# A change to a kernel

A Trainium2 kernel in raw Bass. Each change is traced through the code before it is run; then its result is given, and at the end why.

## The inputs

From the reference program:

~~~python
kernel_name = 'mk_flamingo_gated_d4_seqx_r4_9e7516'
~~~

The reference program's inputs, by name, type and shape:

~~~text
x: float32 [8, 112, 1024]
ctx_4096: float32 [8, 375, 1024]
g_xattn: float32 [4]
g_ffn: float32 [4]
L0_xattn_Wq: float32 [1536, 1024]
L0_xattn_Wk: float32 [384, 1024]
L0_xattn_Wv: float32 [384, 1024]
L0_xattn_Wo: float32 [1024, 1536]
L0_ffn_qweight: int8 [1024, 1024]
L0_ffn_wparams: float32 [1024]
L0_ffn_bias: float32 [1024]
L1_xattn_Wq: float32 [1024, 1024]
L1_xattn_bq: float32 [1024]
L1_xattn_Wk: float32 [1024, 1024]
L1_xattn_bk: float32 [1024]
L1_ffn_Wq: float32 [64, 1024]
L1_ffn_Wr: float32 [48, 64]
L1_ffn_aux_keys: float32 [256, 64]
L1_ffn_aux_values: float32 [256, 1024]
L1_ffn_Wvd: float32 [64, 1024]
L1_ffn_Wvu: float32 [1024, 64]
L1_ffn_Wu1: float32 [256, 1024]
L1_ffn_bu1: float32 [256]
L1_ffn_Wu2: float32 [1, 256]
L1_ffn_bu2: float32 [1]
L1_ffn_gate_w1: float32 []
L1_ffn_gate_bias: float32 []
L1_ffn_log_rel: float32 [256]
L2_xattn_Wq: float32 [1024, 1024]
L2_xattn_Wk: float32 [1024, 256]
L2_xattn_Wv: float32 [1024, 256]
L2_xattn_Wo: float32 [1024, 1024]
L2_ffn_w_gate_up: float32 [8192, 1024]
L2_ffn_w_down: float32 [1024, 4096]
L3_xattn_affine_w: float32 [16]
L3_xattn_affine_b: float32 [1]
L3_ffn_gate_w: float32 [8, 1024]
L3_ffn_lora_A: float32 [8, 64, 1024]
L3_ffn_lora_B: float32 [8, 1024, 64]
~~~

## The kernel

This version passes the check below. Parts that the changes do not touch are left out, as marked.

~~~python
from contextlib import ExitStack
import concourse.bass as bass
from concourse import mybir
F32 = mybir.dt.float32
BF16 = mybir.dt.bfloat16
FP8 = mybir.dt.float8e4
I8 = mybir.dt.int8
U32 = mybir.dt.uint32
ALU = mybir.AluOpType
ACT = mybir.ActivationFunctionType
AX = mybir.AxisListType.X
B, Q, D = 8, 112, 1024
CTX = 375
P = 128
KC = D // P
PAIRS = B // 2
TILES = B * Q // P
CT = 125
CTILES = CTX // CT
# ... lines 20 to 25 left out
        self.full = [ctx.enter_context(nc.semaphore(f"bank_full{k}")) for k in range(8)]
        self.free = [ctx.enter_context(nc.semaphore(f"bank_free{k}")) for k in range(8)]
        self.used = [0] * 8
class Turns:
    def __init__(self, banks, order, rounds):
        self.banks, self.at, self.per = banks, {}, [0] * 8
        for name, k in order:
            self.at[name] = (k, self.per[k])
            self.per[k] += 1
        self.start = list(banks.used)
        for k in range(8):
            banks.used[k] += rounds * self.per[k]
    def tile(self, name):
        return self.banks.tile[self.at[name][0]]
    def full(self, name):
        return self.banks.full[self.at[name][0]]
    def free(self, name):
        return self.banks.free[self.at[name][0]]
    def count(self, name, turn):
        k, n = self.at[name]
        return turn * self.per[k] + (self.start[k] + n + 1)
class Scope:
# ... lines 48 to 51 left out
    def sb(self, name, shape, dt=F32):
        return self.ctx.enter_context(self.nc.sbuf_tensor(f"{self.stage}_{name}", shape, dt))
    def sem(self, name):
        self.sems.append(self.nc.alloc_semaphore(f"{self.stage}_{name}"))
        return self.sems[-1]
# ... lines 57 to 60 left out
class Early:
    def __init__(self, nc, ctx, stage, weights):
        self.weights = weights
        self.sb = {n: ctx.enter_context(nc.sbuf_tensor(f"{stage}_{n}", shape, F32)) for n, (shape, _) in weights.items()}
        self.loaded = {n: [nc.alloc_semaphore(f"{stage}_{n}{i}_loaded") for i in range(len(source))] if isinstance(source, list)
                       else nc.alloc_semaphore(f"{stage}_{n}_loaded") for n, (_, source) in weights.items()}
# ... lines 67 to 75 left out
class MemoryRows:
    def __init__(self, nc, ctx, early, A):
        self.x, self.x_loaded = [early.sb["x"][:, b] for b in range(2)], early.loaded["x"]
# ... lines 79 to 83 left out
        self.var_ready, self.std_ready, self.z_ready = (nc.alloc_semaphore(f"mem_{n}") for n in ("var_ready", "std_ready", "z_ready"))
# ... lines 85 to 87 left out
        self.A = A
# ... lines 89 to 92 left out
    def statistics(self, dve, b):
        dve.wait_ge(self.x_loaded[b], 16)
# ... lines 95 to 98 left out
    def variances(self, dve, first, last):
        dve.drain()
        dve.tensor_scalar(self.std[:, first:last], self.mv[:, first:last, 1], EPS, None, ALU.add).then_inc(self.var_ready, 1)
# ... lines 102 to 120 left out
class Front:
    AHEAD = TILES - 1
    PIECES = 4
    def __init__(self, nc, ctx, A, x_in):
        DK, DQ = 384, 1536
        def sb(name, shape, dt=F32):
            return ctx.enter_context(nc.sbuf_tensor(f"front_{name}", shape, dt, side="right"))
        pair, wide, cT, self.last = sb("wkv", [P, 2 * KC * DK]), sb("wq", [P, KC * DQ]), sb("cT", [P, KC * CTX]), sb("x", [P, D])
        self.first = {"z": sb("z", [Q, D])[:], "cT": cT[:].rearrange("p (k n) -> p k n", k=KC),
                      "wv": pair[:, KC * DK:2 * KC * DK].rearrange("p (k n) -> p k n", k=KC)}
        self.wk, self.wq = pair[:, 0:KC * DK].rearrange("p (k n) -> p k n", k=KC), wide[:].rearrange("p (k n) -> p k n", k=KC)
# ... lines 132 to 142 left out
        self.loaded = {n: nc.alloc_semaphore(f"front_{n}_loaded") for n in self.first}
        self.x_loaded = [nc.alloc_semaphore(f"front_x_loaded{t}") for t in range(self.AHEAD)]
        self.w_loaded = [nc.alloc_semaphore(f"front_w_loaded{i}") for i in range(self.PIECES)]
        self.rows_loaded, self.rows_scaled, self.w_cast, self.var_ready, self.std_ready, self.shift_ready, self.z_ready, self.q_ready = (
            nc.alloc_semaphore(f"front_{n}") for n in (
                "rows_loaded", "rows_scaled", "w_cast", "var_ready", "std_ready", "shift_ready", "z_ready", "q_ready"))
        self.sems = list(self.loaded.values()) + self.x_loaded + self.w_loaded + [
# ... lines 150 to 153 left out
    def load_weights(self, eng, qweightT, wparams, bias):
# ... lines 155 to 158 left out
        eng.dma_start(self.wp, rows(wparams, P)).then_inc(self.rows_loaded, 16)
        eng.dma_start(self.bi, rows(bias, P)).then_inc(self.rows_loaded, 16)
# ... lines 161 to 168 left out
    def statistics(self, dve, t):
# ... lines 170 to 174 left out
        dve.tensor_scalar(self.std[:, t, :], self.mv[:, t, 1:2], EPS, None, ALU.add).then_inc(self.var_ready, 1)
# ... lines 176 to 185 left out
    def normal(self, act, t):
        act.wait_ge(self.shift_ready, t + 1)
        if t < self.AHEAD:
            act.wait_ge(self.x_loaded[t], 16)
        if t >= 2:
            act.wait_ge(self.q_ready, t - 1)
        act.activation(self.z[:, t % 2, :], self.x[t], ACT.Identity, bias=self.shift[:, t, :], scale=self.rstd[:, t, :]).then_inc(self.z_ready, 1)
    def quantised(self, dve, t):
# ... lines 194 to 203 left out
        dve.tensor_scalar(self.q[:, t, :], z, MAGIC, QMAX, ALU.subtract, ALU.min).then_inc(self.q_ready, 1)
        dve.drain()
class GatherBuffers:
    def __init__(self, nc, ctx, numbers, A):
        self.numbers, self.A = numbers, A
        self.whole = ctx.enter_context(nc.sbuf_tensor("gather_whole", [P, 16, 4096], FP8))
        flat = self.whole[:].rearrange("p u n -> p (u n)")
        self.spread = flat[:, 0:32768].bitcast(BF16).rearrange("p (c n) -> p c n", c=4)
        self.aT = flat[:, 32768:49152].bitcast(F32).rearrange("p (k n) -> p k n", k=KC)
        self.bT = flat[:, 49152:65536].bitcast(F32).rearrange("p (k n) -> p k n", k=4)
        self.part = [ctx.enter_context(nc.sbuf_tensor(f"gather_part{i}", [P, 2, 63], BF16)) for i in range(3)]
# ... lines 215 to 218 left out
    def load_spread(self, eng, b, c, loaded, spread):
        for w, r0, n in ((0, 0, 114), (1, 114, 9)):
            eng.dma_start(spread[r0:r0 + n, c, :], self.numbers[b, w, 32 * c:32 * (c + 1), :].rearrange("r c -> (r c)")
                          .rearrange("(a n) -> a n", a=1).broadcast_to([n, 4 * D])).then_inc(loaded, 16)
    def made_table(self, dve, bank, s, consts):
# ... lines 224 to 233 left out
        dve.tensor_tensor(self.part[2][0:CH, s], self.rest[0:CH], self.part[1][0:CH, s], ALU.subtract)
# ... lines 235 to 239 left out
class Consts:
    def __init__(self, nc, ctx):
        s = Scope(nc, ctx, "const")
        self.ident = s.sb("ident", [P, P])
        self.identb = s.sb("identb", [P, P], BF16)
        self.gates = s.sb("gates", [P, 8])
def rows(v, n):
    return v.rearrange("(a d) -> a d", a=1).broadcast_to([n, v.shape[0]])
# ... lines 248 to 251 left out
def setup(nc, C, banks, g_xattn, g_ffn, masks, first):
    with ExitStack() as ctx:
# ... lines 254 to 257 left out
        def _(sp):
            first.load(sp, "z")
            sp.dma_start(C.ident[:], masks["ident"]).then_inc(loaded, 16)
            sp.dma_start(C.gates[:, 0:4], rows(g_xattn, P)).then_inc(loaded, 16)
            sp.dma_start(C.gates[:, 4:8], rows(g_ffn, P)).then_inc(loaded, 16)
            first.load(sp, "cT")
# ... lines 264 to 271 left out
        def _(dve):
            dve.wait_ge(loaded, 48)
            dve.tensor_copy(C.identb[:], C.ident[:])
        @block.tensor
        def _(pe):
            for k in range(8):
                pe.sem_inc(banks.free[k], 1)
def stream_x(sp, x, x_in, x_out, x_loaded, x_done, x_stored):
    for s in range(2):
        sp.dma_start(x[:, s, :], x_in[s]).then_inc(x_loaded[s], 16)
    def store(b, p, s):
        sp.wait_ge(x_done, b + 1)
        sp.dma_start(x_out[b], x[:, s, :]).then_inc(x_stored[s], 16)
        sp.wait_ge(x_stored[s], p * 16 + 16)
    with sp.Fori(0, PAIRS - 1) as p:
        for s in range(2):
            store(p * 2 + s, p, s)
            sp.dma_start(x[:, s, :], x_in[p * 2 + (s + 2)]).then_inc(x_loaded[s], 16)
    for s in range(2):
        store(B - 2 + s, PAIRS - 1, s)
def every_pair(eng, pair):
# ... lines 293 to 305 stand in the diff
        for s in range(2):
            sp.wait_ge(x_done, p * 2 + (s + 1))
            sp.dma_start(x_out[p * 2 + s], x[:, s, :]).then_inc(x_stored[s], 16)
            sp.wait_ge(x_stored[s], p * 16 + 16)
            if not last:
                sp.dma_start(x[:, s, :], x_in[p * 2 + (s + 2)]).then_inc(x_loaded[s], 16)
    every_pair(sp, pair)
class Norm:
    def __init__(self, s, n, rows=Q, name="ln"):
        self.stats = s.sb(f"{name}_stats", [rows, n, 2, 6])
        rest = s.sb(f"{name}_mv", [rows, 4 * n])
# ... lines 317 to 320 left out
    def statistics(self, dve, x, i):
# ... lines 322 to 326 left out
        dve.tensor_scalar(self.std[:, i, :], self.mv[:, i, 1:2], EPS, None, ALU.add).then_inc(self.var_ready, 1)
# ... lines 328 to 330 left out
    def in_place(self, dve, z, z_loaded, p, z_ready):
        for s in range(2):
            dve.wait_ge(z_loaded[s], p * 16 + 16)
            self.statistics(dve, z[:, s, :], s)
        for s in range(2):
            self.scale(dve, z[:, s, :], z[:, s, :], s, p * 2 + s).then_inc(z_ready, 1)
    def scale(self, dve, x, z, i, b):
# ... lines 338 to 340 left out
        return dve.tensor_scalar(z, x, self.mv[:, i, 0:1], self.rstd[:, i, :], ALU.subtract, ALU.mult)
class Nearest:
    def __init__(self, s, tiles, slots, ranks, A, spare=None):
        self.tiles, self.slots, self.ranks, self.A = tiles, slots, ranks, A
# ... lines 345 to 356 left out
    def load(self, sp, b, slot):
        sp.wait_ge(self.xy_free, b + 1)
        sp.dma_start(self.xy[:, slot], self.A["planes"][b].rearrange("(a n) -> a n", a=1).broadcast_to([P, 2 * D])
# ... lines 360 to 408 left out
def quantised_ffn(nc, C, banks, x_out, front, ahead):
    x_out = token_tiles(x_out)
    with ExitStack() as ctx:
        s_ = Scope(nc, ctx, "qffn")
        s_.sems += front.sems
        x, q, w, wp, bi, ascale = front.x, front.q, front.w, front.wp, front.bi, front.ascale
        qT = s_.sb("qT", [P, 2, KC, P], BF16)
        qT_ready, bias_added, x_done, x_stored = (s_.sem(n) for n in ("qT_ready", "bias_added", "x_done", "x_stored"))
# ... lines 417 to 420 left out
        def _(sp):
            ahead.load(sp, "wq", "wk")
            for b in range(TILES):
                sp.wait_ge(x_done, b + 1)
                sp.dma_start(x_out[b], x[b]).then_inc(x_stored, 16)
                if b == 1:
                    sp.wait_ge(x_stored, 32)
                    ahead.load(sp, "z")
            sp.wait_ge(x_stored, 16 * TILES)
        @block.vector
        def _(dve):
            def finished(b):
# ... lines 433 to 444 left out
                dve.drain().then_inc(x_done, 1)
# ... lines 446 to 454 left out
        def _(pe):
# ... lines 456 to 465 left out
            for b in range(TILES):
# ... lines 467 to 472 left out
                for k in range(KC):
                    for n in range(2):
                        t = ("y", b, n)
                        mm = pe.matmul(turns.tile(t)[0:P, :], qT[:, b % 2, k, :], w[:, k, n * 512:(n + 1) * 512],
# ... lines 477 to 480 left out
        def _(act):
            def turned(b):
# ... lines 483 to 487 left out
                act.copy(qT[:, b % 2, :, :], o[:, 0:KC * P].rearrange("p (k q) -> p k q", k=KC)).then_inc(turns.free(t), 1)
# ... lines 489 to 496 left out
        def _(pool):
            pool.wait_ge(front.rows_scaled, 2)
            pool.wait_ge(front.q_ready, TILES - 1)
            for b in range(TILES):
                pool.wait_ge(front.z_ready, b + 1)
                pool.tensor_tensor(x[b], x[b], bi, ALU.add).then_inc(bias_added, 1)
def turn_rows(pe, C, turns, src, name, s, p, n=2, rows=Q):
    for h in range(n):
        t = (name, s, h)
        pe.wait_ge(turns.free(t), turns.count(t, p))
        for k in range(4):
            c = (4 * h + k) * P
            mm = pe.transpose(turns.tile(t)[:, k * rows:(k + 1) * rows], src[:, c:c + P], C.ident[0:rows, 0:rows])
        mm.then_inc(turns.full(t), 1)
def copy_turned(act, turns, dst, name, s, p, ready, n=2, rows=Q):
    for h in range(n):
        t = (name, s, h)
        act.wait_ge(turns.full(t), turns.count(t, p))
        act.activation(dst[:, 4 * h:4 * h + 4, :], turns.tile(t)[:, 0:4 * rows].rearrange("p (k q) -> p k q", k=4),
# ... lines 516 to 525 left out
def plain_attention(nc, C, banks, gate, x_in, x_out, A, nearest, early, ahead, rise):
    SCALE = float(D) ** -0.5
    with ExitStack() as ctx:
        s_ = Scope(nc, ctx, "plain")
        s_.sems += early.sems
        wq, wk = early.sb["wq"], early.sb["wk"]
        bq, bk = s_.sb("bq", [P, KC]), s_.sb("bk", [P, KC])
        x, z = s_.sb("x", [Q, 2, D]), early.sb["z"]
        zT, qT, tT = (s_.sb(n, [P, 2, KC, Q]) for n in ("zT", "qT", "tT"))
# ... lines 535 to 541 stand in the diff
        x_loaded = [s_.sem(f"x_loaded{i}") for i in range(2)]
        x_stored = [s_.sem(f"x_stored{i}") for i in range(2)]
        z_loaded = early.loaded["z"]
        ctx_loaded = [s_.sem(f"ctx_loaded{i}") for i in range(2)]
        ctx_free = [s_.sem(f"ctx_free{i}") for i in range(2)]
# ... lines 547 to 557 stand in the diff
        @block.sync
        def _(sp):
            def ahead_loads():
# ... lines 561 to 571 stand in the diff
                for s in range(2):
                    pool.wait_ge(ctx_free[s], p + 1)
                    pool.dma_start(cT[:, s], A["ctxT"][p * 2 + s].rearrange("(k p) n -> p k n", p=P)).then_inc(ctx_loaded[s], 16)
                    pool.dma_start(cN[:, s], A["ctx_4096"][p * 2 + s].rearrange("(t p) n -> p t n", p=CT)).then_inc(ctx_loaded[s], 16)
        @block.tensor
        def _(pe):
            pe.wait_ge(wq_loaded, 16)
# ... lines 579 to 584 stand in the diff
                    for i in range(4):
                        t = (name, i)
                        pe.wait_ge(now.free(t), now.count(t, turn))
                        for c in range(2):
                            for k in range(KC):
                                if ready and (i, c) == (0, 0) and k % 2 == 0:
                                    pe.wait_ge(ready, p * 4 + (k // 2 + 1))
                                mm = pe.matmul(now.tile(t)[:, c * 2 * Q:(c + 1) * 2 * Q], w[:, k, (2 * i + c) * P:(2 * i + c + 1) * P],
                                               src[:, :, k, :], start=(k == 0), stop=(k == KC - 1))
# ... lines 594 to 601 stand in the diff
                    pe.wait_ge(tT_ready, p * 4 + 4)
# ... lines 603 to 612 stand in the diff
                        for n in range(2):
                            pe.wait_ge(z_ready, p * 2 + (n + 3))
                            turn_rows(pe, C, turns, z[:, n], "zT", n, p)
                    t = ("pT", s, 0)
                    pe.wait_ge(probs_ready, p * 2 + (s + 1))
                    pe.wait_ge(now.free(t), now.count(t, turn))
                    for k in range(CTILES):
                        mm = pe.transpose(now.tile(t)[0:CT, k * Q:(k + 1) * Q], pr[:, s, k * CT:(k + 1) * CT], C.ident[0:Q, 0:Q])
                    mm.then_inc(now.full(t), 1)
                for s in range(2):
                    pe.wait_ge(pT_ready, p * 2 + (s + 1))
                    for h in range(2):
                        t = ("o", s, h)
                        pe.wait_ge(now.free(t), now.count(t, turn))
                        for k in range(CTILES):
# ... lines 628 to 634 stand in the diff
                norm.root(act, s, s)
            for s in range(2):
                copy_turned(act, first, zT[:, s], "zT", s, 0, zT_ready)
            act.wait_ge(b_loaded, 32)
            def pair(p, last):
                now, turn = (final, 0) if last else (turns, p)
                def next_rows(s, h):
# ... lines 642 to 645 left out
                    if h == 1:
                        act.drain().then_inc(zT_ready, 1)
                for i in range(4):
                    if i < 3:
                        points.squares(act, p * 2, 0, i, i % 2)
                    t = ("qT", i)
                    act.wait_ge(now.full(t), now.count(t, turn))
                    for c in range(2):
                        k = 2 * i + c
                        op = act.activation(qT[:, :, k, :], now.tile(t)[:, c * 2 * Q:(c + 1) * 2 * Q].rearrange("p (s q) -> p s q", s=2),
                                            ACT.Identity, bias=bq[:, k:k + 1])
                    op.then_inc(now.free(t), 1)
# ... lines 658 to 664 left out
                for i in range(4):
                    if i < 3:
                        points.squares(act, p * 2 + 1, 1, i, (3 + i) % 2)
                    t = ("tT", i)
                    act.wait_ge(now.full(t), now.count(t, turn))
                    for s in range(2):
                        op = act.activation(tT[:, s, 2 * i:2 * i + 2, :],
                                            now.tile(t)[:, 0:4 * Q].rearrange("p (c s q) -> p s c q", c=2, s=2)[:, s], ACT.Copy)
                    op.then_inc(now.free(t), 1)
                    act.drain().then_inc(tT_ready, 1)
                for s in range(2):
                    t = ("S", s, 0)
                    act.wait_ge(max_ready, p * 2 + (s + 1))
                    act.activation(pr[:, s, :], now.tile(t)[0:Q, 0:CTX], ACT.Exp, bias=nmax[:, s, :], scale=SCALE,
                                   accum_out=rsum[:, s, :])
                    act.drain().then_inc(now.free(t), 1)
# ... lines 681 to 687 left out
                points.store(act, p * 2 + 1)
            every_pair(act, pair)
            points.stored(act)
        @block.vector
        def _(dve):
            for s in range(2):
# ... lines 694 to 699 stand in the diff
                    points.begin(dve, p * 2 + s, s, p)
# ... lines 701 to 708 stand in the diff
                        rise.variances(dve, 0, 2)
                if last:
                    rise.coefficients(dve, 0, 2, 1, C.gates[0:P, 5:6])
                    for b in range(2):
                        rise.normal(dve, b)
                    dve.drain()
                    for b in range(2):
                        rise.grown(dve, b)
# ... lines 717 to 728 stand in the diff
                    dve.reciprocal(coef[:, s, :], rsum[:, s, :])
                    dve.wait_ge(now.full(t), now.count(t, turn))
                    dve.tensor_copy(pT[:, s, :, :], now.tile(t)[0:CT, 0:CTILES * Q].rearrange("p (k q) -> p k q", q=Q))\
                       .then_inc(now.free(t), 1)
                    dve.drain().then_inc(pT_ready, 1)
                    dve.tensor_scalar(coef[:, s, :], coef[:, s, :], C.gates[0:Q, gate:gate + 1], None, ALU.mult)
                dve.drain()
                for s in range(2):
                    dve.wait_ge(x_loaded[s], p * 16 + 16)
                    for h in range(2):
                        t = ("o", s, h)
                        c = slice(h * 512, (h + 1) * 512)
                        dve.wait_ge(now.full(t), now.count(t, turn))
                        dve.scalar_tensor_tensor(out=x[:, s, c], in0=now.tile(t)[0:Q, :], scalar=coef[:, s, :],
# ... lines 743 to 749 stand in the diff
    GROUPS = (TILES + 1) // 2
    x_in, x_out = token_tiles(x_in), token_tiles(x_out)
    def size(p):
        return min(2, TILES - 2 * p)
    with ExitStack() as ctx:
        s_ = Scope(nc, ctx, "mem")
# ... lines 756 to 774 left out
        nmax, rsum, coef, learned, unsure, keep = (
            s_.sb(n, [P, 2]) for n in ("nmax", "rsum", "coef", "learned", "unsure", "keep"))
# ... lines 777 to 779 left out
        rise.x_loaded = rise.x_loaded + [s_.sem(f"x_loaded{b}") for b in range(2, TILES)]
        x_loaded = rise.x_loaded
# ... lines 782 to 786 left out
        zT_ready, query_ready, hid_ready, rq_ready, learned_ready, un_ready, gate_ready = (
            s_.sem(n) for n in ("zT_ready", "query_ready", "hid_ready", "rq_ready", "learned_ready", "un_ready", "gate_ready"))
        max_ready, w_ready, wT_ready, v_ready, x_done, x_stored = (
            s_.sem(n) for n in ("max_ready", "w_ready", "wT_ready", "v_ready", "x_done", "x_stored"))
# ... lines 791 to 800 left out
        turns = Turns(banks, order, 1)
        small = [(bu2, rows(A["L1_ffn_bu2"], P)), (gw1, rows(A["L1_ffn_gate_w1"], P)), (gbias, rows(A["L1_ffn_gate_bias"], P)),
                 (rel, rows(A["L1_ffn_log_rel"], P))]
        keys = [(wrT, A["L1_ffn_WrT"]), (keysT, A["L1_ffn_aux_keysT"]), (wu2, A["L1_ffn_Wu2"])]
# ... lines 805 to 807 left out
        def _(sp):
            def load(b):
                sp.dma_start(x[b], x_in[b]).then_inc(x_loaded[b], 16)
# ... lines 811 to 820 left out
            for b in range(TILES):
                sp.wait_ge(x_done, b + 1)
                sp.dma_start(x_out[b], x[b]).then_inc(x_stored, 16)
            sp.wait_ge(x_stored, 16 * TILES)
# ... lines 825 to 829 left out
        def _(pe):
# ... lines 831 to 841 left out
            def query(p):
# ... lines 843 to 847 left out
                pe.wait_ge(zT_ready, p * 2 + size(p))
# ... lines 849 to 862 left out
            def routing_keys():
                pe.wait_ge(key_loaded, 16 * len(keys))
# ... lines 865 to 1123 left out
def latent_attention(nc, C, banks, gate, x_in, x_out, A, nearest, front, next_gate):
    H, KV, HD = 16, 4, 96
    G = H // KV
    S = CTX + Q
    DK, DQ = KV * HD, H * HD
    OC = DQ // P
    QS = OC // 2
    SCALE = float(HD) ** -0.5
    KT = [(k * CT, CT) for k in range(CTILES)] + [(CTX, Q)]
    x_tiles, y_tiles = token_tiles(x_in), token_tiles(x_out)
    with ExitStack() as ctx:
        s_ = Scope(nc, ctx, "latent")
        wk, wv = front.wk, front.first["wv"]
        wq, wo = front.wq, s_.sb("wo", [P, OC, D])
        x, z = front.last, front.first["z"]
        cT, zT = front.first["cT"], s_.sb("zT", [P, KC, 2, Q])
        kT, kL, v = s_.sb("kT", [HD, KV, S]), s_.sb("kL", [HD, KV, Q]), s_.sb("v", [P, 4, DK])
        wide = s_.sb("wide", [P, 2 * D])
        qT = [wide[0:HD, 0:H * Q].rearrange("p (h q) -> p h q", h=H), s_.sb("qT", [HD, H, Q])[:]]
        pr, pT = s_.sb("probs", [Q, 3, S]), s_.sb("probsT", [P, 2, 4, 2, Q])
        oT = s_.sb("oT", [P, 2, OC, P])
        nmax, rsum = s_.sb("nmax", [Q, H]), s_.sb("rsum", [Q, H])
        points = Nearest(s_, [0, 1, 2, 3, 4], 1, nearest, A, wide[:].rearrange("p (c n) -> p c n", c=2))
        norm = Norm(s_, 1)
        wk_loaded, wq_loaded, wo_loaded = (s_.sem(n) for n in ("wk_loaded", "wq_loaded", "wo_loaded"))
        x_loaded, x_stored = (s_.sem(n) for n in ("x_loaded", "x_stored"))
        wv_loaded, z_loaded, ctx_loaded = (front.loaded[n] for n in ("wv", "z", "cT"))
        z_ready, zT_ready, v_ready, kT_ready, qT_ready = (
            s_.sem(n) for n in ("z_ready", "zT_ready", "v_ready", "kT_ready", "qT_ready"))
        max_ready, exp_ready, sum_ready, probs_ready, pT_ready, half_done, oT_ready, x_done = (
            s_.sem(n) for n in ("max_ready", "exp_ready", "sum_ready", "probs_ready", "pT_ready", "half_done", "oT_ready", "x_done"))
# ... lines 1155 to 1217 left out
        def _(pe):
# ... lines 1219 to 1233 left out
            def keys(b, tiles):
# ... lines 1235 to 1327 left out
        def _(act):
# ... lines 1329 to 1338 left out
            def keys(b, i):
# ... lines 1340 to 1383 left out
            for b in range(B):
# ... lines 1385 to 1418 left out
                for h in range(H):
# ... lines 1420 to 1423 left out
                    act.activation(pr[:, h % 3, :], turns.tile(t)[0:Q, 0:S], ACT.Exp, bias=nmax[:, h:h + 1],
                                   accum_out=rsum[:, h:h + 1]).then_inc(turns.free(t), 1)
# ... lines 1426 to 1516 left out
def grouped_attention(nc, C, banks, gate, x_in, x_out, A, wall, scales, codes, early, nearest, numbers, spare):
    HD, QUADS = 32, 8
    DKV = 256
    SCALE = float(HD) ** -0.5
    N, UNITS = B * QUADS, 3 * B
    x_in, x_out = token_tiles(x_in), token_tiles(x_out)
# ... lines 1523 to 1546 left out
    with ExitStack() as ctx:
        s_ = Scope(nc, ctx, "grouped")
        s_.sems += early.sems
        wk, wv, wq, wo = (early.sb[n] for n in ("wk", "wv", "wq", "wo"))
        x, z = spare["x"], s_.sb("z", [P, D])
        q = z
        zT, qT, oT = s_.sb("zT", [P, KC, P]), s_.sb("qT", [P, 3, KC, Q]), s_.sb("oT", [P, 3, KC, P])
        cT = [early.sb["ctx0"], s_.sb("ctx1", [P, KC, CTX])]
        kT, v = s_.sb("kT", [P, 2, 2, CTX]), s_.sb("v", [CT, 2, CTILES, DKV])
        pr, pT = s_.sb("probs", [Q, 2, 4, CTX]), s_.sb("probsT", [CT, CTILES, 4, Q])
        nmax, rsum = s_.sb("nmax", [Q, 2, 4]), s_.sb("rsum", [Q, 2, 4])
# ... lines 1558 to 1560 left out
        scale, rscale, part = s_.sb("scale", [P, 4, 4]), s_.sb("rscale", [P, 2, 4]), s_.sb("part", [P, 4])
# ... lines 1562 to 1571 left out
        x_loaded = [s_.sem(f"x_loaded{i}") for i in range(2)]
        x_stored = [s_.sem(f"x_stored{i}") for i in range(2)]
        ctx_loaded = [s_.sem(f"ctx_loaded{i}") for i in range(2)]
        z_loaded = s_.sem("z_loaded")
        z_ready, zT_ready, k_ready, v_ready, q_ready, qT_ready = (
            s_.sem(n) for n in ("z_ready", "zT_ready", "k_ready", "v_ready", "q_ready", "qT_ready"))
        max_ready, exp_ready, sum_ready, probs_ready, pT_ready, last_ready, oT_ready, x_done = (
            s_.sem(n) for n in ("max_ready", "exp_ready", "sum_ready", "probs_ready", "pT_ready", "last_ready", "oT_ready", "x_done"))
# ... lines 1580 to 1782 left out
        def _(act):
# ... lines 1784 to 1818 left out
            def exponents(g):
                i = g % 2
                for j in range(4):
                    t = ("S", g, j)
                    act.wait_ge(max_ready, 4 * g + j + 1)
                    act.activation(pr[:, i, j, :], turns.tile(t)[0:Q, 0:CTX], ACT.Exp, bias=nmax[:, i, j:j + 1],
                                   accum_out=rsum[:, i, j:j + 1]).then_inc(turns.free(t), 1)
# ... lines 1826 to 1992 left out
def hadamard_ffn(nc, C, banks, gate, x_in, x_out, A, scales, codes, gather, early):
    F, NF, STEPS = 4096, 32, 8
    LAST = (TILES - 1) % 2
    G = NF // STEPS
    x_in, x_out = token_tiles(x_in), token_tiles(x_out)
    with ExitStack() as ctx:
        s_ = Scope(nc, ctx, "ffn")
# ... lines 2000 to 2007 left out
        qT, hqT = s_.sb("qT", [P, KC, P], BF16), s_.sb("hqT", [P, NF, P], BF16)
# ... lines 2009 to 2014 left out
        sgu_loaded, wd_loaded, sdb_ready, z_loaded = (s_.sem(n) for n in ("sgu_loaded", "wd_loaded", "sdb_ready", "z_loaded"))
        gu_loaded = [s_.sem(f"gu_loaded{i}") for i in range(4)]
        passed = s_.sem("passed")
        x_loaded = [s_.sem(f"x_loaded{i}") for i in range(2)]
        x_stored = [s_.sem(f"x_stored{i}") for i in range(2)]
        q_ready, qT_ready, gs_ready, sl_ready, us_ready, h_ready = (
            s_.sem(n) for n in ("q_ready", "qT_ready", "gs_ready", "sl_ready", "us_ready", "h_ready"))
        ha_ready, ha_free, hq_ready, hqT_ready, x_done = (
# ... lines 2023 to 2076 left out
        def _(pe):
# ... lines 2078 to 2133 left out
            def spread(b):
# ... lines 2135 to 2185 left out
        def _(act):
# ... lines 2187 to 2195 left out
            def gate_and_up(b, quantise):
                for j in range(STEPS):
# ... lines 2198 to 2209 left out
                    for i in range(G):
                        f = G * j + i
                        op = act.activation(us[:, j % 2, i, :], ahead.tile(t)[:, i * P:(i + 1) * P], ACT.Copy,
                                            scale=sgu[:, 8 + f // 4, f % 4:f % 4 + 1])
# ... lines 2214 to 2218 left out
            for i in range(2):
                t = ("sd", i)
                act.wait_ge(prep.full(t), prep.count(t, 0))
                act.activation(sdb[:, i * 512:(i + 1) * 512], prep.tile(t)[0:P, :], ACT.Copy,
                               scale=C.gates[0:P, gate:gate + 1]).then_inc(prep.free(t), 1)
# ... lines 2224 to 2420 left out
def gather_experts(nc, C, banks, gate, gate_ffn, x_in, x_out, A, gather, early):
# ... lines 2422 to 2428 left out
    with ExitStack() as ctx:
        s_ = Scope(nc, ctx, "points")
# ... lines 2431 to 2435 left out
        count = consts[:, 8:9]
# ... lines 2437 to 2439 left out
        spread, onehot = [gather.spread, s_.sb("spread", [P, 4, 4 * D], BF16)], s_.sb("onehot", [P, 3, D], BF16)
# ... lines 2441 to 2448 left out
        nmax, both = s_.sb("nmax", [Q, 1]), s_.sb("both", [Q, 1])
        h, hT = s_.sb("h", [Q, RE]), s_.sb("hT", [P, RE // P, Q])
        numbered = s_.sem("numbered")
        x_loaded = [early.loaded["x0"]] + [s_.sem(f"x_loaded{b}") for b in range(1, B)]
        spread_loaded = [[s_.sem(f"spread_loaded{i}{c}") for c in range(4)] for i in range(2)]
        back_loaded = [s_.sem(f"back_loaded{i}") for i in range(2)]
        flat_ready, flat_stored, x_stored = (s_.sem(n) for n in ("flat_ready", "flat_stored", "x_stored"))
        shift_ready, z_ready, table_ready, onehot_ready, val_ready = (
            s_.sem(n) for n in ("shift_ready", "z_ready", "table_ready", "onehot_ready", "val_ready"))
        zm_ready, zT_ready, max_ready, prob_ready, h_ready, hT_ready, x_done = (
# ... lines 2459 to 2581 left out
        def _(act):
# ... lines 2583 to 2597 left out
            def scaled(out, src, i, n, ready):
                act.wait_ge(shift_ready, n + 1)
                act.activation(out, src, ACT.Identity, bias=shift[:, i, :], scale=norm.rstd[:, i, :]).then_inc(ready, 1)
            def experts(m, t):
# ... lines 2602 to 2608 left out
                if t == 9:
                    act.wait_ge(max_ready, m + 1)
                    act.activation(prob[:], turns.tile(("gate", m))[0:Q, 0:NE], ACT.Exp, bias=nmax[:]).then_inc(turns.free(("gate", m)), 1)
# ... lines 2612 to 2614 left out
                if t == 21:
                    act.wait_ge(x_done, m + 1)
                    act.dma_start(x_out[m], x[m]).then_inc(x_stored, 16)
            for b in (1, 2):
                act.dma_start(x[b], x_in[b]).then_inc(x_loaded[b], 16)
            for u in range(ROUNDS):
                b, k = u // K, u % K
                if k == 0 and b + 3 < B:
                    act.dma_start(x[b + 3], x_in[b + 3]).then_inc(x_loaded[b + 3], 16)
# ... lines 2624 to 2633 left out
            act.wait_ge(x_stored, 16 * B)
        @block.vector
        def _(dve):
# ... lines 2637 to 2657 left out
            def kept(u):
# ... lines 2659 to 2664 left out
                dve.tensor_reduce(val[:, k].rearrange("p r t -> p t r"), turns.tile(t)[:, 0:KC * RA].rearrange("p (t r a) -> p t r a", t=KC, r=R),
                                  AX, ALU.max).then_inc(turns.free(t), 1)
# ... lines 2667 to 2699 left out
            def experts(m, t):
# ... lines 2701 to 2705 left out
                if t == 8:
                    g = ("gate", m)
                    dve.wait_ge(turns.full(g), turns.count(g, 0))
                    dve.tensor_reduce(nmax[:], turns.tile(g)[0:Q, 0:NE], AX, ALU.max, negate=True).then_inc(max_ready, 1)
                if t == 10:
                    weighed(m)
                if t == 11:
                    g = ("h", m)
                    dve.wait_ge(turns.full(g), turns.count(g, 0))
                    dve.tensor_tensor(h[:].rearrange("q (e r) -> q e r", e=NE), turns.tile(g)[0:Q, :].rearrange("q (e r) -> q e r", e=NE),
                                      w8[:].unsqueeze(2).broadcast_to([Q, NE, RANK]), ALU.mult).then_inc(turns.free(g), 1)
                    dve.drain().then_inc(h_ready, 1)
                if t in (18, 20):
# ... lines 2719 to 2721 left out
                    dve.tensor_tensor(x[m][:, c], turns.tile(g)[0:Q, :], x[m][:, c], ALU.add).then_inc(turns.free(g), 1)
                    if t == 20:
                        dve.drain().then_inc(x_done, 1)
# ... lines 2725 to 2729 left out
            for u in range(ROUNDS):
# ... lines 2731 to 2735 left out
                if k == 2 and b + 1 < B:
                    dve.wait_ge(x_loaded[b + 1], 16)
# ... lines 2738 to 2746 left out
NAMES = ["x", "ctx_4096", "g_xattn", "g_ffn", "L0_xattn_Wq", "L0_xattn_Wk", "L0_xattn_Wv", "L0_xattn_Wo",
         "L0_ffn_qweight", "L0_ffn_wparams", "L0_ffn_bias", "L1_xattn_Wq", "L1_xattn_bq", "L1_xattn_Wk",
         "L1_xattn_bk", "L1_ffn_Wq", "L1_ffn_Wr", "L1_ffn_aux_keys", "L1_ffn_aux_values", "L1_ffn_Wvd",
# ... lines 2750 to 2753 left out
def layout(a):
# ... lines 2755 to 2769 left out
    out["L2_weights"] = np.concatenate([gu, out.pop("L2_ffn_w_down").reshape(8, P, 4 * D)])
    out["planes"] = a["ctx_4096"][:, 0:2].reshape(B, 2 * D)
    out["points"] = a["ctx_4096"][:, 0:2].reshape(B, 2, KC, P).transpose(0, 3, 1, 2)
    order = [16 * (m // 4) + 4 * j + m % 4 for m in range(8) for j in range(4)]
    out["L2_xattn_Wq"] = a["L2_xattn_Wq"].reshape(D, 32, 32)[:, order].reshape(D, D)
# ... lines 2775 to 2780 stand in the diff
        out[name] = a[name].reshape(1)
    h = np.ones((1, 1), np.float32)
    while len(h) < P:
        h = np.block([[h, h], [h, -h]]).astype(np.float32)
    out["ident"] = np.eye(P, dtype=np.float32)
# ... lines 2786 to 2796 left out
def program(nc, A, x_in, x_out):
    with ExitStack() as ctx:
        banks = Banks(nc, ctx)
        C = Consts(nc, ctx)
        def dram(name, shape, dt=F32):
# ... lines 2802 to 2807 left out
        x = [x_in] + [dram(f"x_{n}", (B, Q, D)) for n in range(1, 7)]
        with ExitStack() as shared:
            front = Front(nc, shared, A, x_in)
            setup(nc, C, banks, A["g_xattn"], A["g_ffn"], A, front)
            latent_attention(nc, C, banks, 0, x[0], x[1], A, idx, front, 4)
            one, two, three = ExitStack(), ExitStack(), ExitStack()
            mem = early(one, "mem", {"x": ([P, 2, D], [token_tiles(x[3])[t] for t in range(2)])}, wu1T="L1_ffn_Wu1T")
            plain = early(two, "plain", {"z": ([Q, 2, D], [x[2][b] for b in range(2)])}, wq="L1_xattn_WqT", wk="L1_xattn_Wk")
            quantised_ffn(nc, C, banks, x[2], front, plain)
        rise = MemoryRows(nc, three, mem, A)
        plain_attention(nc, C, banks, 1, x[2], x[3], A, idx, plain, mem, rise)
        two.close()
        with one:
            with ExitStack() as two:
                grouped = early(two, "grouped", {"ctx0": ([P, KC, CTX], A["ctxT"][0].rearrange("(k p) n -> p k n", p=P))},
                                wk="L2_xattn_Wk", wv="L2_xattn_Wv", wq="L2_xattn_Wq", wo="L2_xattn_Wo")
                memory_ffn(nc, C, banks, 5, x[3], x[4], A, mem, rise, grouped)
                three.close()
                grouped_attention(nc, C, banks, 2, x[4], x[5], A, A["L2_weights"], scales, codes, grouped, idx, numbers, mem.sb)
        with ExitStack() as two:
# ... lines 2828 to 2830 left out
            hadamard_ffn(nc, C, banks, 6, x[5], x[6], A, scales, codes, gather, points)
            gather_experts(nc, C, banks, 3, 7, x[6], x_out, A, gather, points)
def kernel(**inputs):
# ... lines 2834 to 2838 left out
    A = {n: nc.dram_tensor(n, v.shape, mybir.dt.from_np(v.dtype), kind="ExternalInput").ap() for n, v in arrays.items()}
# ... lines 2840 to 2842 left out
~~~

## The check

Each version is built for the chip and then run in the instruction-level simulator with its race detector on. The run must end, and the outputs must be finite and agree with the reference within bounds. A version can fail by a data race, a semaphore race, a deadlock, NaN or inf, wrong values, a read of memory that it has not written, or a refusal by the build. The simulator fills memory that was never written with NaN and refuses most reads of bytes that still belong to an earlier tile.

## Change 1, to the kernel above

~~~diff
--- before.py
+++ after.py
@@ -293,13 +293,14 @@
     with eng.Fori(0, PAIRS - 1) as p:
         pair(p, False)
     pair(PAIRS - 1, True)
-def stream_ahead(sp, x, z, x_in, x_out, x_loaded, z_loaded, x_done, x_stored, z_used, at_last):
+def stream_ahead(sp, x, z, x_in, x_out, x_loaded, z_loaded, x_done, x_stored, z_used, at_last, z_summed):
     for s in range(2):
         sp.dma_start(x[:, s, :], x_in[s]).then_inc(x_loaded[s], 16)
     def pair(p, last):
         if not last:
             for s in range(2):
                 sp.wait_ge(*z_used(s, p))
+                sp.wait_ge(*z_summed(s, p))
                 sp.dma_start(z[:, s, :], x_in[p * 2 + (s + 2)]).then_inc(z_loaded[s], 16)
         else:
             at_last()
@@ -535,7 +536,10 @@
         cT, cN = s_.sb("ctxT", [P, 2, KC, CTX]), s_.sb("ctx", [CT, 2, CTILES, D])
         pr, pT = s_.sb("probs", [Q, 2, CTX]), s_.sb("probsT", [CT, 2, CTILES, Q])
         nmax, rsum, coef = (s_.sb(n, [Q, 2, 1]) for n in ("nmax", "rsum", "coef"))
-        qbk, total = s_.sb("qbk", [Q, 2, 1]), s_.sb("total", [Q, 2, 1])
+        qbk, total = s_.sb("qbk", [Q, 2, 2, 1]), s_.sb("total", [Q, 2, 1])
+        spread_keys, key_products = s_.sb("spread_keys", [Q, D]), s_.sb("key_products", [P, KC + 2])
+        flat_t, flat_p = tT[:].rearrange("p s k q -> p (s k q)"), pr[:].rearrange("q s n -> q (s n)")
+        key_row, row_product, z_product = flat_t[:, 0:D], flat_t[:, D:D + D // 2].bitcast(BF16), flat_p[:, 0:D // 2].bitcast(BF16)
         points = Nearest(s_, [5, 6, 7], 2, nearest, A)
         norm = Norm(s_, 2)
         wq_loaded, wk_loaded, b_loaded = early.loaded["wq"], early.loaded["wk"], s_.sem("b_loaded")
@@ -547,11 +551,13 @@
         z_ready, zT_ready, qT_ready, tT_ready = (s_.sem(n) for n in ("z_ready", "zT_ready", "qT_ready", "tT_ready"))
         max_ready, probs_ready, pT_ready, x_done = (
             s_.sem(n) for n in ("max_ready", "probs_ready", "pT_ready", "x_done"))
+        key_row_loaded, products_ready, qbk_ready = (s_.sem(n) for n in ("key_row_loaded", "products_ready", "qbk_ready"))
         rows_turned = [(("zT", s, h), 4 * s + h) for s in range(2) for h in range(2)]
         scored = [(("qT", i), (2, 3, 6, 7)[i]) for i in range(4)] + [(("tT", i), (0, 1, 4, 5)[i]) for i in range(4)]
         scored += [((st, s, 0), 4 * s + b0) for st, b0 in (("S", 2), ("pT", 3)) for s in range(2)]
         result = [(("o", s, h), 4 * s + h) for s in range(2) for h in range(2)]
         first = Turns(banks, rows_turned, 1)
+        spread = Turns(banks, [(("keys", i), (0, 1, 4)[i]) for i in range(3)], 1)
         turns = Turns(banks, scored + rows_turned + result, PAIRS - 1)
         final = Turns(banks, scored + result, 1)
         block = ctx.enter_context(nc.Block())
@@ -561,11 +567,12 @@
                 ahead.load(sp)
                 rise.load(sp)
             stream_ahead(sp, x, z, x_in, x_out, x_loaded, z_loaded, x_done, x_stored,
-                         lambda s, p: (zT_ready, p * 2 + (s + 1)), ahead_loads)
+                         lambda s, p: (zT_ready, p * 2 + (s + 1)), ahead_loads, lambda s, p: (qbk_ready, p * 2 + (s + 1)))
         @block.gpsimd
         def _(pool):
             pool.dma_start(bq[:], A["L1_xattn_bq"]).then_inc(b_loaded, 16)
             pool.dma_start(bk[:], A["L1_xattn_bk"]).then_inc(b_loaded, 16)
+            pool.dma_start(key_row, rows(A["L1_xattn_bk_row"], P)).then_inc(key_row_loaded, 16)
             with pool.Fori(0, PAIRS) as p:
                 for s in range(2):
                     points.load(pool, p * 2 + s, s)
@@ -579,6 +586,16 @@
             for s in range(2):
                 pe.wait_ge(z_ready, s + 1)
                 turn_rows(pe, C, first, z[:, s], "zT", s, 0)
+            def keys_spread():
+                pe.wait_ge(products_ready, 1)
+                for i in range(3):
+                    t = ("keys", i)
+                    pe.wait_ge(spread.free(t), spread.count(t, 0))
+                    for j in range(4 if i < 2 else 1):
+                        k = 4 * i + j
+                        mm = pe.matmul(spread.tile(t)[0:Q, j * P:(j + 1) * P], key_products[:, k:k + 1].broadcast_to([P, Q]), C.ident[:],
+                                       start=True, stop=True)
+                    mm.then_inc(spread.full(t), 1)
             def pair(p, last):
                 now, turn = (final, 0) if last else (turns, p)
                 def projected(name, w, src, ready):
@@ -594,8 +611,9 @@
                         mm.then_inc(now.full(t), 1)
                 pe.wait_ge(zT_ready, p * 2 + 2)
                 projected("qT", wq, zT, None)
+                if p == 0:
+                    keys_spread()
                 pe.wait_ge(wk_loaded, 16)
-                pe.wait_ge(b_loaded, 32)
                 projected("tT", wk, qT, qT_ready)
                 for s in range(2):
                     t = ("S", s, 0)
@@ -603,10 +621,7 @@
                     pe.wait_ge(ctx_loaded[s], p * 32 + 32)
                     pe.wait_ge(now.free(t), now.count(t, turn))
                     for k in range(KC):
-                        pe.matmul(now.tile(t)[0:Q, 0:CTX], tT[:, s, k, :], cT[:, s, k, :], start=(k == 0), stop=(k == KC - 1))
-                    for k in range(KC):
-                        mm = pe.matmul(now.tile(t)[0:Q, 400:401], qT[:, s, k, :], bk[:, k:k + 1], start=(k == 0),
-                                       stop=(k == KC - 1))
+                        mm = pe.matmul(now.tile(t)[0:Q, 0:CTX], tT[:, s, k, :], cT[:, s, k, :], start=(k == 0), stop=(k == KC - 1))
                     mm.then_inc(now.full(t), 1)
                 for s in range(2):
                     if s == 1 and not last:
@@ -628,7 +643,8 @@
                             mm = pe.matmul(now.tile(t)[0:Q, :], pT[:, s, k, :], cN[:, s, k, h * 512:(h + 1) * 512],
                                            start=(k == 0), stop=(k == CTILES - 1))
                         mm.then_inc(now.full(t), 1)
-            every_pair(pe, pair)
+            for p in range(PAIRS):
+                pair(p, p == PAIRS - 1)
         @block.scalar
         def _(act):
             for s in range(2):
@@ -694,6 +710,34 @@
                 dve.sem_inc(ctx_free[s], 1)
             points.credits(dve)
             norm.in_place(dve, z, z_loaded, 0, z_ready)
+            dve.wait_ge(b_loaded, 32)
+            dve.wait_ge(wq_loaded, 16)
+            dve.wait_ge(key_row_loaded, 16)
+            for k in range(KC):
+                dve.tensor_tensor_reduce(out=row_product, in0=wq[:, k, :], in1=key_row, scale=1.0, scalar=0.0, op0=ALU.mult, op1=ALU.add,
+                                         accum_out=key_products[:, k:k + 1])
+                dve.drain()
+            dve.tensor_tensor(bk[:], bk[:], bq[:], ALU.mult)
+            dve.drain()
+            dve.tensor_reduce(key_products[:, KC:KC + 1], bk[:], AX, ALU.add)
+            dve.drain().then_inc(products_ready, 1)
+            def keys_spread():
+                for i in range(3):
+                    t = ("keys", i)
+                    dve.wait_ge(spread.full(t), spread.count(t, 0))
+                    if i < 2:
+                        op = dve.tensor_copy(spread_keys[:, i * 512:(i + 1) * 512], spread.tile(t)[0:Q, :])
+                    else:
+                        op = dve.tensor_reduce(key_products[0:Q, KC + 1:KC + 2], spread.tile(t)[0:Q, 0:P], AX, ALU.add)
+                    op.then_inc(spread.free(t), 1)
+                dve.drain()
+            def summed(p):
+                for s in range(2):
+                    dve.tensor_tensor_reduce(out=z_product, in0=z[:, s, :], in1=spread_keys[:], scale=1.0, scalar=0.0, op0=ALU.mult, op1=ALU.add,
+                                             accum_out=qbk[:, p % 2, s, :])
+                    dve.drain()
+                    dve.tensor_tensor(qbk[:, p % 2, s, :], qbk[:, p % 2, s, :], key_products[0:Q, KC + 1:KC + 2], ALU.add).then_inc(qbk_ready, 1)
+                dve.drain()
             def pair(p, last):
                 now, turn = (final, 0) if last else (turns, p)
                 for s in range(2):
@@ -701,8 +745,13 @@
                 for s in range(2):
                     for i in range(3):
                         points.sort(dve, p * 2 + s, s, i, (3 * s + i) % 2)
+                    if s == 0 and p == 0:
+                        keys_spread()
+                        summed(0)
                     if s == 0 and not last:
                         norm.in_place(dve, z, z_loaded, p + 1, z_ready)
+                        dve.drain()
+                        summed(p + 1)
                     if s == 0 and last:
                         for b in range(2):
                             rise.statistics(dve, b)
@@ -717,12 +766,11 @@
                 for s in range(2):
                     t = ("S", s, 0)
                     dve.wait_ge(now.full(t), now.count(t, turn))
-                    dve.tensor_copy(qbk[:, s, :], now.tile(t)[0:Q, 400:401])
                     dve.tensor_reduce(nmax[:, s, :], now.tile(t)[0:Q, 0:CTX], AX, ALU.max, negate=True)
                     dve.drain()
-                    dve.tensor_tensor(total[:, s, :], nmax[:, s, :], qbk[:, s, :], ALU.subtract)
+                    dve.tensor_tensor(total[:, s, :], nmax[:, s, :], qbk[:, p % 2, s, :], ALU.subtract)
                     dve.drain()
-                    dve.tensor_scalar(nmax[:, s, :], total[:, s, :], qbk[:, s, :], SCALE, ALU.add, ALU.mult).then_inc(max_ready, 1)
+                    dve.tensor_scalar(nmax[:, s, :], total[:, s, :], qbk[:, p % 2, s, :], SCALE, ALU.add, ALU.mult).then_inc(max_ready, 1)
                 for s in range(2):
                     t = ("pT", s, 0)
                     dve.wait_ge(probs_ready, p * 2 + (s + 1))
@@ -743,7 +791,8 @@
                                                  in1=x[:, s, c], op0=ALU.mult, op1=ALU.add).then_inc(now.free(t), 1)
                     dve.drain().then_inc(x_done, 1)
                     dve.drain().then_inc(ctx_free[s], 1)
-            every_pair(dve, pair)
+            for p in range(PAIRS):
+                pair(p, p == PAIRS - 1)
 def memory_ffn(nc, C, banks, gate, x_in, x_out, A, early, rise, ahead):
     BOT, RDIM, NSLOT, HU = 64, 48, 256, 256
     TAU_LOW, TAU_HIGH, EARLY_EXIT = 0.5, 2.0, 0.05
@@ -2775,6 +2824,7 @@
     out["L2_xattn_Wo"] = a["L2_xattn_Wo"].reshape(32, 32, D)[order].reshape(D, D)
     out["L3_lora_AT"] = out.pop("L3_ffn_lora_A").reshape(512, D).T
     out["L3_lora_BT"] = out.pop("L3_ffn_lora_B").transpose(0, 2, 1).reshape(512, D)
+    out["L1_xattn_bk_row"] = a["L1_xattn_bk"]
     for name in ("L1_xattn_bq", "L1_xattn_bk", "L1_ffn_bu1", "L1_ffn_Wu2"):
         out[name] = a[name].reshape(-1, P).T
     for name in ("L1_ffn_gate_w1", "L1_ffn_gate_bias"):
~~~

### Trace

1. Hunks in order.
 - `stream_ahead` gains `z_summed`, a second wait before each z reload.
 - `qbk` becomes [Q,2,2,1]. `spread_keys` [Q,D] and `key_products` [P,10] are new. `key_row` and `row_product` view `tT`; `z_product` views `pr`.
 - Three semaphores are new, and a `spread` Turns sits on banks 0, 1, 4 between `first` and `turns`.
 - Sync passes the `qbk_ready` counts. Pool loads `key_row`.
 - PE gains `keys_spread`, loses its `b_loaded` wait and the column-400 matmuls, and unrolls its pairs.
 - DVE gains the key products, `keys_spread` and `summed`, reads `qbk[:, p % 2, s, :]`, and unrolls.
 - `layout` adds `L1_xattn_bk_row`.

2. Are the views in range? `tT` has 2·8·112 = 1792 floats per partition. `key_row` takes 0..1023; `row_product` takes 1024..1535, which is 1024 bf16. `pr` has 750 floats on Q partitions, and `z_product` takes 0..511, also 1024 bf16. All shapes match [.,1024] inputs.

3. Does the Act write of `tT` in pair 0 overtake the DVE reads of `key_row`? Act writes after `now.full(("tT", i))`. PE issues those matmuls after its `keys_spread`, whose first line is `pe.wait_ge(products_ready, 1)`. DVE increments that from a drain after all eight products. The pool DMA into `key_row` is covered because DVE waits `key_row_loaded` at 16, on a semaphore with one DMA. The chain DMA → DVE → PE → Act is complete.

4. Does `z_product` hit live probabilities? `summed(0)` and `summed(1)` run in DVE pair 0 before any `max_ready`, and Act's Exp waits for `max_ready`. In pair 1, `summed(2)` writes `pr` while pair 0's values may still be in use. DVE in pair 0 waited `now.full(t)` of pT for s = 0 and s = 1, raised by the last PE transpose that reads `pr`; matmuls complete in order. Those transposes followed Exp through `probs_ready`. `summed(3)` in pair 2 is the same, and the last pair calls none. Lines 681 to 687 of Act are left out; nothing printed reads `pr` later.

5. Bank counts. Let u be a bank's use count before this stage. `first` takes u+1 on every bank. Then `spread` takes u+2 on 0, 1, 4. `turns` starts at u+2 on banks 0, 1, 4 and u+1 on the others. PE issues zT, then qT on 2, 3, 6, 7, then keys on 0, 1, 4, then tT on 0, 1, 4, 5, the reserved order. Act frees zT, and DVE frees each keys tile by `op.then_inc(spread.free(t), 1)`. So tT on bank 0 waits for DVE's release, and bank 5 skips the keys turn consistently. Each free increment follows the full of its own turn, so two increments never compete for one wait.

6. PSUM contents: tiles 0 and 1 take four 128-column matmuls, each `start=True, stop=True`. The Trainium skill's PSUM page says `first_mm` clears bits, not data, so the earlier columns survive since nothing accumulates. Tile 2 writes columns 0..127, and the reduce reads exactly 0:P. The second and later matmuls do not read key columns that DVE is changing: column 9 is written after all of tile 2's matmul, which reads column 8.

7. Is the arithmetic right? `wq[:, k, :]` has input rows on partitions and outputs along the free axis, as the projection uses it. Its product with the bias row, summed, gives Wq·bk for input k·128+p. The matmul with a broadcast stationary [P,Q] and identity moving [P,P] gives out[q,j] = key_products[j,k], so `spread_keys` holds index k·128+j in z's order. Column 8 sums to bq·bk. Moreover `total` subtracts `qbk` and the next line adds it back, so rounding there has only a small effect. The bf16 product output is discarded; the accumulator tile is fp32.

8. Who reads `bk` after `dve.tensor_tensor(bk[:], bk[:], bq[:], ALU.mult)`? Apart from the new `dve.tensor_reduce` behind its drain, the only printed readers were the removed PE matmuls, whose `b_loaded` wait left with them. DVE waits `b_loaded` at 32 before overwriting. Act only reads `bq`, which is unchanged, and keeps its own wait.

9. Does z get overwritten before `summed` reads it? SP's load for pair p+1, slot s, needs `zT_ready` and `qbk_ready` ≥ 2p+s+1. For p = 0: values 1 and 2 come from `summed(0)`. For p = 1: 3 and 4 come from `summed(1)`, in DVE pair 0. For p = 2: 5 and 6, from `summed(2)` in pair 1. The increment is on an add that follows a drain after the z read. All increments come from DVE alone, in order.

10. Can the new waits close a cycle? DVE pair 0: sorts of slot 0 need Act's squares, interleaved with qT copies, which need PE's qT. PE's qT waits for zT, the `wq` load and banks that are already free. DVE then waits for keys, needing `products_ready` (already raised) and the zT banks that Act freed before its pairs. `summed(0)` raises 1 and 2, which release SP's z loads, which `norm.in_place(1)` awaits. Act's wait for the new variance, in left-out lines, stands before its tT copies and depends on DVE reaching `in_place`, which needs nothing from tT. PE may stall on tT banks, freed by DVE already. No cycle appears.

11. Same-engine hazards on DVE: the VectorE page warns that a back-to-back read-after-write is stale. The products drain each time; `bk` is drained before its reduce, `spread_keys` and column 9 before `summed`, z after `in_place`, and `qbk` between accumulator and add, with a closing drain. `qbk` slot: pair 0 reads 0 while `summed(1)` filled 1; pair 1 fills 0 only after pair 0's DVE reads.

12. Unrolling gives integers to helpers that already take them: the last pair calls `points.begin` and `points.sort` with p = 3, and `turn_rows` and `norm.in_place` are called with 0 before the pairs. The loops left rolled in Act, Pool and SP use the same counts. `L1_xattn_bk_row` is added before the DRAM tensors are made, and `rows` takes its 1024 values.

13. Operands: at most one PSUM input per DVE instruction, all start at partition 0, and PE writes fp32. The fp32 stationary with step 0 is a plain free-axis pattern. Space: growth is about 4.1 KiB; the total cannot be formed because Nearest and the MemoryRows buffers are left out. It stays a residual risk, as does a builder check on the bf16 `out` beside an fp32 accumulator.

14. Weighing: no ordering, count or value fault was found. The riskiest access is `z_product` over `pr`, closed by DVE's own wait on the pT `now.full(t)` of the previous pair. The forecast is that the version passes, with build refusal as the main remainder.

Verdict before the run: it passes the check (chance of passing: 82 in 100).

### Result

The version passed the check. It also gave the right result on a Trainium2 chip.

## Why change 1 passed

A near version failed with a data race:

~~~text
RaceCondition: Single-core race (core 0)
WRITE(plain_tT) without proper synchronization with prior op WRITE(plain_tT) which is DVE instruction #952, but this WRITE is only synchronized with DVE instructions through #950.
Prior Instruction I-8394 : DVE TENSOR_TENSOR_REDUCE wait:S[plain_key_row_loaded]>=16 out=[dt.bfloat16@plain_tT_set+2048:[[3584, 128], [1, 1024]], dt.float32@plain_key_products_set:[[10, 128], [1, 1]]] in=[dt.float32@plain_wq_set:[[8192, 128], [1, 1024]], dt.float32@plain_tT_set:[[1792, 128], [1, 1024]], 0, 1] isa_opcode=174 verify=True op_name=TENSOR_TENSOR_REDUCE rd1_en=True subdim=0 shape=CustomDveShape.TTSS imm2=0.0 row=1 perf_max=0 stateful=False 
[cut]
~~~

From that version to this one:

~~~diff
--- before.py
+++ after.py
@@ -717,4 +717,5 @@
                 dve.tensor_tensor_reduce(out=row_product, in0=wq[:, k, :], in1=key_row, scale=1.0, scalar=0.0, op0=ALU.mult, op1=ALU.add,
                                          accum_out=key_products[:, k:k + 1])
+                dve.drain()
             dve.tensor_tensor(bk[:], bk[:], bq[:], ALU.mult)
             dve.drain()
~~~

The easiest place to break was the loop over `KC`. Each of its eight `tensor_tensor_reduce` calls writes the same scratch, `row_product`, a view of `tT`. No semaphore stands between two trips; only the `dve.drain()` inside the loop orders them.

The near version lacks exactly that drain. Its message names a WRITE of `plain_tT` against a prior WRITE, DVE instruction #952, with synchronisation only through #950. I-8394 is the trip for k = 0: it waits on `plain_key_row_loaded`, and its `key_products` output has no offset. Its bf16 output starts at element 2048, byte 4096, where `row_product` begins. The second instruction is cut off; it is likely the next trip's product.

The rule comes from the message: being later on the DVE queue does not order a second write of the same bytes; completion must be established first. The VectorE page supports this only for a read after a write, which it measures stale without a wait. It gives no such measurement for two writes. Whether the near version harms a chip was not run.

The other overlay uses are closed too: Act's `tT` writes come after `products_ready`, and the two `z_product` writes of each `summed` have a drain between them.

The trace in hindsight. Step 11 decided it with "The products drain each time", but gave only stale reads as the reason; the repeated write of `row_product` was never named, and step 14 ranked `z_product` riskiest.

Step 5 is false: "`first` takes u+1 on every bank". `4 * s + h` gives banks 0, 1, 4, 5 only. So "u+1 on the others" is false as well: `turns` starts at u+1 on bank 5 and at u on 2, 3, 6, 7. Step 10's "tT banks, freed by DVE already" holds for 0, 1, 4; bank 5 is released by Act's copy.

Steps 4 and 10 leaned partly on left-out Act lines, and step 7 on the unprinted weight load. The pass settles step 13's doubts over space and the bf16 output.

To carry over. When a loop of Vector instructions discards its main output into one shared scratch buffer, check that a drain or wait separates consecutive writes of it, even though nothing reads the scratch.
